# Four-layer graph attention and mixture-of-experts network over batched graphs

A Trainium2 kernel in raw Bass, and a series of changes to it. Each change is traced through the code, then its result is given.

The kernel takes the graphs in groups of four (`GB = 4`, `T = 512` tokens) and passes each group through graph attention `g0`, expert layer `p0`/`f0`, graph attention `g1` and expert layer `p1`/`f1`. Each compute engine's block runs its own pieces in the sequence of `ORDER`, while `LAG` sets `f0`, `g1` and `p1` one group and `f1` two groups behind `g0`. PE writes matmuls and transposes into eight PSUM tensors of [128, 512] fp32; Scalar and Vector evacuate them, and Pool normalises, adds the first residual and keeps held copies of `x1`, `x3` and the mask. Most semaphores count once per group or chunk: a consumer of a per-group count waits for `g + 1`, and `earlier` waits for an earlier group's readers before a buffer is reused. A setup phase loads and splits the weights, fills constants on Pool and releases the main pieces through `fills_done`, `setup_ready` and `picked`.

## The inputs

The reference program's inputs, by name, type and shape:

~~~text
x: float32 [128, 128, 128]
adj: int32 [128, 128, 128]
L0_gnn_W: float32 [128, 128]
L0_gnn_a: float32 [256, 1]
L0_ffn_router_w: float32 [32, 128]
L0_ffn_router_b: float32 [32]
L0_ffn_W1: float32 [32, 128, 32]
L0_ffn_b1: float32 [32, 32]
L0_ffn_W2: float32 [32, 32, 128]
L0_ffn_b2: float32 [32, 128]
L1_gnn_W: float32 [128, 128]
L1_gnn_a: float32 [2, 128]
L1_gnn_bias: float32 [128]
L1_ffn_router_w1: float32 [128, 64]
L1_ffn_router_b1: float32 [64]
L1_ffn_router_w2: float32 [64, 6]
L1_ffn_router_b2: float32 [6]
L1_ffn_expert_w1: float32 [6, 128, 128]
L1_ffn_expert_b1: float32 [6, 128]
L1_ffn_expert_w2: float32 [6, 128, 128]
L1_ffn_expert_b2: float32 [6, 128]
L1_ffn_expert_w3: float32 [6, 128, 128]
L1_ffn_expert_b3: float32 [6, 128]
~~~

## The kernel

This version passes the check below. Parts that the changes do not touch are left out, as marked.

~~~python
from contextlib import ExitStack
import concourse.bass as bass
from concourse import mybir
F32 = mybir.dt.float32
F32R = mybir.dt.float32r
BF16 = mybir.dt.bfloat16
I32 = mybir.dt.int32
ALU = mybir.AluOpType
ACT = mybir.ActivationFunctionType
AX_X = mybir.AxisListType.X
NEG_BIG = -9000000000000000.0
SLOPE = 0.2
EPS = 1e-5
UNSELECTED = -1e30
LAG = {"g0": 0, "p0": 0, "f0": 1, "g1": 1, "p1": 1, "f1": 2}
DEPTH = max(LAG.values())
ORDER = [
    ("f0", "hold"), ("g1", "hold"), ("f1", "hold"),
    ("f0", "chunk0"), ("g0", "norm"), ("f0", "chunk1"), ("g0", "flip"), ("f0", "chunk2"),
     ("g0", "project"), ("f0", "chunk3"), ("g0", "row"), ("f0", "chunk4"), ("g0", "scores"),
     ("f0", "chunk5"), ("g0", "softmax"), ("f0", "chunk6"), ("g0", "flip_probs"), ("f0", "chunk7"),
     ("g0", "mix"), ("f0", "chunk8"), ("p0", "norm"), ("f0", "chunk9"), ("f0", "tail"),
     ("f1", "up0"), ("p0", "flip"), ("f1", "up1"), ("g1", "norm"), ("f1", "mid0"), ("p0", "route"),
     ("f1", "up2"), ("p0", "spread"), ("f1", "mid1"), ("g1", "flip"), ("f1", "down0"),
     ("g1", "project"), ("f1", "up3"), ("f1", "mid2"), ("g1", "row"), ("f1", "down1"),
     ("g1", "scores"), ("f1", "up4"), ("f1", "mid3"), ("g1", "softmax"), ("f1", "down2"),
     ("f1", "up5"), ("g1", "flip_probs"), ("f1", "mid4"), ("f1", "down3"), ("g1", "mix"),
     ("f1", "mid5"), ("p1", "norm"), ("f1", "down4"), ("p1", "flip"), ("f1", "down5"),
     ("p1", "hidden"), ("f1", "tail"), ("p1", "route"), ("p1", "spread")]
class Named:
    def __init__(self, **things):
        self.__dict__.update(things)
def four_layer_kernel(nc, x, adj, g0_w, g0_w_turned, g0_a, g1_w, g1_w_turned, g1_a, g1_bias,
                      f0_router, f0_router_b, f0_w1, f0_b1, f0_w2, f0_b2,
                      f1_router1, f1_router1_b, f1_router2, f1_router2_b,
                      f1_w1, f1_b1, f1_w2, f1_b2, f1_w3, f1_b3,
                      eye, rank0, rank1, gate_pick, out):
    B, N, D = x.shape
    P = 128
    assert N == P and D == P
    GB = 4
    T = GB * N
    GROUPS = B // GB
    E0 = f0_router.shape[1]
    CH = f0_w1.shape[1] // P
    R1 = f1_router1.shape[1]
    E1 = f1_router2.shape[1]
    KR = 32
    REP = P // KR
    PARTS = 3
    ctx = ExitStack()
    with ctx:
        def sb(name, shape, dt=F32):
            return ctx.enter_context(nc.sbuf_tensor(name, shape, dt))
        def sem(name):
            return ctx.enter_context(nc.semaphore(name))
        hid_bank = [ctx.enter_context(nc.psum_tensor(f"hid_bank{i}", [P, T], F32)) for i in range(3)]
        out_bank = ctx.enter_context(nc.psum_tensor("out_bank", [P, T], F32))
        gate_bank = ctx.enter_context(nc.psum_tensor("gate_bank", [P, T], F32))
        flip_bank = ctx.enter_context(nc.psum_tensor("flip_bank", [P, T], F32))
        score_bank = ctx.enter_context(nc.psum_tensor("score_bank", [P, T], F32))
        value_bank = ctx.enter_context(nc.psum_tensor("value_bank", [P, T], F32))
# ... lines 63 to 67 left out
        eps_sb = sb("eps_sb", [P, GB])
        one_sb = sb("one_sb", [P, 1])
        rank0_sb = sb("rank0_sb", [P, E0])
        rank1_sb = sb("rank1_sb", [P, E1])
# ... lines 72 to 81 left out
        split_sources = {
            "w1_f0": (CH * P, f0_w1), "w2_f0": (CH * P, f0_w2.rearrange("(c p) d -> p c d", p=P)),
            "rt1": (R1, f1_router1), "w1_f1": (E1 * P, f1_w1), "w2_f1": (E1 * P, f1_w2),
            "w3_f1": (E1 * P, f1_w3)}
        raw, hi, lo = {}, {}, {}
        for name, (cols, _) in split_sources.items():
            raw[name] = sb(f"{name}_raw", [P, cols])
            hi[name] = sb(f"{name}_hi", [P, cols], F32R)
            lo[name] = sb(f"{name}_lo", [P, cols], F32R)
        bias_raw = {"b1_f0": sb("b1_f0_raw", [P, CH * P]), "b2_f0": sb("b2_f0_raw", [P, D]),
                    "b3_f1": sb("b3_f1_raw", [P, D])}
        bias16 = {"b1_f0": sb("b1_f0_16", [P, CH * P], BF16), "b2_f0": sb("b2_f0_16", [P, D], BF16),
                  "b3_f1": sb("b3_f1_16", [P, D], BF16)}
        part_tmp = sb("part_tmp", [P, CH * P], BF16)
        x0 = sb("x0", [P, GB, D])
        x1 = sb("x1", [P, GB, D])
        x1_held = sb("x1_held", [P, GB, D])
        x2 = sb("x2", [P, GB, D])
        x2_bias = sb("x2_bias", [P, GB, D])
        x3 = sb("x3", [P, GB, D])
        x3_held = sb("x3_held", [P, GB, D])
        x4 = sb("x4", [P, GB, D])
        adj_sb = sb("adj_sb", [P, GB, N], I32)
        norm = {}
        for k, src in (("g0", x0), ("p0", x1), ("g1", x2), ("p1", x3)):
            norm[k] = Named(
                src=src, stats=sb(f"{k}_stats", [P, GB, 6]), mean_var=sb(f"{k}_mean_var", [P, GB, 2]),
                var_eps=sb(f"{k}_var_eps", [P, GB]), rstd=sb(f"{k}_rstd", [P, GB]),
                normed=sb(f"{k}_normed", [P, GB, D]),
                **{s: sem(f"{k}_{s}") for s in ("stats_done", "var_ready", "eps_added", "rstd_ready",
                                                "normed_ready", "flipped")})
        gnn = {}
        for k, w, w_turned, a in (("g0", g0_w, g0_w_turned, g0_a), ("g1", g1_w, g1_w_turned, g1_a)):
            gnn[k] = Named(
                w_dram=w, w_turned_dram=w_turned, a_dram=a,
                w=sb(f"{k}_w", [P, D]),
                w_turned=sb(f"{k}_w_turned", [P, D]),
                a=sb(f"{k}_a", [P, 2]),
                score_w=sb(f"{k}_score_w", [P, 2]),
                masked=sb(f"{k}_masked", [P, T], BF16),
                normed_t=sb(f"{k}_normed_t", [P, T]),
                values=sb(f"{k}_values", [P, T]),
                src_dst=sb(f"{k}_src_dst", [P, GB, 2]),
                rest1=sb(f"{k}_rest1", [P, GB]), rest2=sb(f"{k}_rest2", [P, GB]),
                dst_parts=sb(f"{k}_dst_parts", [P, GB, KR], BF16),
                dst_rows=sb(f"{k}_dst_rows", [KR, T], BF16),
                scores=sb(f"{k}_scores", [P, GB, N]), leaky=sb(f"{k}_leaky", [P, GB, N]),
                neg_max=sb(f"{k}_neg_max", [P, GB]), neg_leaky_max=sb(f"{k}_neg_leaky_max", [P, GB]),
                probs=sb(f"{k}_probs", [P, GB, N]), row_sum=sb(f"{k}_row_sum", [P, GB]),
                row_rcp=sb(f"{k}_row_rcp", [P, GB]), probs_t=sb(f"{k}_probs_t", [P, T]),
                **{s: sem(f"{k}_{s}") for s in (
                    "mask_ready", "normed_t_ready", "src_dst_done", "values_done", "src_dst_ready",
                    "part1_ready", "rest1_ready", "part2_ready", "rest2_ready", "dst_parts_ready",
                    "rows_flipped", "rows_ready", "scores_done", "values_ready", "scores_ready",
                    "neg_max_ready", "neg_leaky_max_ready", "leaky_ready", "probs_ready",
                    "row_rcp_ready", "probs_flipped", "probs_t_ready", "mixed", "x_ready")})
        mixed_relu = sb("mixed_relu", [P, GB, D])
        mixed_relu_ready = sem("mixed_relu_ready")
        x2_bias_ready = sem("x2_bias_ready")
        x1_held_ready = sem("x1_held_ready")
        x3_held_ready = sem("x3_held_ready")
        p0 = Named(
            hi=sb("p0_hi", [P, T], F32R), lo=sb("p0_lo", [P, T], F32R),
            logits=sb("p0_logits", [P, GB, E0]), top=sb("p0_top", [P, GB]),
            at_top=sb("p0_at_top", [P, GB, E0]), ranked=sb("p0_ranked", [P, GB, E0]),
            first=sb("p0_first", [P, GB]), onehot=sb("p0_onehot", [P, GB, REP, E0], BF16),
            spread=sb("p0_spread", [P, T], BF16),
            link=sem("p0_link"), LINKS=5,
            **{s: sem(f"p0_{s}") for s in ("hi_ready", "lo_ready", "logits_done", "onehot_ready",
                                           "spread_flipped", "spread_ready")})
        p1 = Named(
            hi=sb("p1_hi", [P, T], F32R), lo=sb("p1_lo", [P, T], F32R), hidden=sb("p1_hidden", [P, T]),
            t6={s: sb(f"p1_{s}", [P, GB, E1]) for s in (
                "logits", "shifted", "exps", "probs", "at_top", "ranked", "first", "others", "at_second",
                "ranked2", "second", "gate1", "gate2", "gates", "rest1", "rest2")},
            t1={s: sb(f"p1_{s}", [P, GB]) for s in (
                "neg_max", "sum", "rcp", "top", "rank_top", "next", "rank_next", "gap", "exp_gap",
                "gap_sum", "weight1", "weight2")},
            parts=sb("p1_parts", [P, GB, REP, KR], BF16),
            spread=sb("p1_spread", [P, T], BF16),
            link=sem("p1_link"), LINKS=26,
            **{s: sem(f"p1_{s}") for s in (
                "hi_ready", "lo_ready", "hidden_done", "hidden_ready", "logits_done", "shifted_ready",
                "exps_ready", "gap_ready", "exp_gap_ready", "parts_ready", "spread_flipped",
                "spread_ready")})
        f0 = Named(
            hi=[sb(f"f0_hi{i}", [P, T], F32R) for i in range(3)],
            lo=[sb(f"f0_lo{i}", [P, T], F32R) for i in range(3)], sum_t=sb("f0_sum_t", [P, T]),
            **{s: sem(f"f0_{s}") for s in (
                "up_done", "hi_ready", "lo_ready", "down_done", "sum_ready", "sum_flipped", "x_ready")})
        f1 = Named(
            relu1=[sb(f"f1_relu1_{i}", [P, T]) for i in range(2)],
            hi1=[sb(f"f1_hi1_{i}", [P, T], F32R) for i in range(2)],
            lo1=[sb(f"f1_lo1_{i}", [P, T], F32R) for i in range(2)],
            relu2=[sb(f"f1_relu2_{i}", [P, T]) for i in range(2)],
            gated=[sb(f"f1_gated_{i}", [P, T]) for i in range(2)],
            hi2=[sb(f"f1_hi2_{i}", [P, T], F32R) for i in range(2)],
            lo2=[sb(f"f1_lo2_{i}", [P, T], F32R) for i in range(2)],
            sum_t=sb("f1_sum_t", [P, T]),
            **{s: sem(f"f1_{s}") for s in (
                "up_done", "relu1_ready", "hi1_ready", "lo1_ready", "gate_done", "mid_done",
                "relu2_ready", "gated_ready", "hi2_ready", "lo2_ready", "down_done",
                "sum_ready", "sum_flipped", "x_ready")})
        weights_in = sem("weights_in")
        x_in = sem("x_in")
        adj_in = sem("adj_in")
        x_out = sem("x_out")
        fills_done = sem("fills_done")
        hi_split = sem("hi_split")
        setup_link = sem("setup_link")
        picked = sem("picked")
        score_w_done = sem("score_w_done")
        setup_ready = sem("setup_ready")
        plain_loads = [
            (ident, eye), (rank0_sb, rank0), (rank1_sb, rank1), (pick_f32, gate_pick),
            (bias_g1, g1_bias.partition_broadcast(P)), (rt0, f0_router),
# ... lines 198 to 204 left out
        LOADS = 16 * (len(plain_loads) + len(split_sources))
        NSPLIT = len(split_sources)
# ... lines 207 to 209 left out
        def per_graph(tile, b, width=N):
            return tile[:, b * width:(b + 1) * width]
        def flat(tile):
            return tile[:, :, :].rearrange("p b n -> p (b n)")
        def wide(column, width):
            return column[:, :].unsqueeze(2).broadcast_to([P, GB, width])
        def every_graph(row, width):
            return row[:, :].unsqueeze(1).broadcast_to([P, GB, width])
        def nth(g, i, n):
            return g * n + (i + 1)
        def earlier(eng, signal, g, back=1, i=0, n=1):
            if not isinstance(g, int) or g >= back:
                eng.wait_ge(signal, nth(g - back, i, n))
        def ahead(g, by):
            return min(g + by + 1, GROUPS) if isinstance(g, int) else g + by + 1
        def apart(eng):
            eng.wait_ge(fills_done, 1)
        def run(eng, pieces):
# ... lines 228 to 240 left out
        def _(sp):
# ... lines 242 to 262 left out
                store(g - 3)
                load_next(g)
            for g in range(GROUPS - 3, GROUPS):
                store(g)
            sp.wait_ge(x_out, 16 * GROUPS)
        @block.gpsimd
        def _(pool):
            nc.gpsimd.memset(ones16[:, :], 1.0)
            nc.gpsimd.memset(minus_half[:, :], -0.5)
            nc.gpsimd.memset(eps_sb[:, :], EPS)
            nc.gpsimd.memset(one_sb[:, :], 1.0)
            nc.gpsimd.memset(p1.parts[:, :, :, :], 0.0)
            for k in ("g0", "g1"):
                nc.gpsimd.memset(gnn[k].dst_parts[:, :, :], 0.0)
            nc.gpsimd.memset(bias16["b2_f0"][:, :], 0.0)
            nc.gpsimd.memset(bias16["b3_f1"][:, :], 0.0)
            nc.gpsimd.memset(bias16["b1_f0"][:, :], 0.0).then_inc(fills_done, 1)
            pool.wait_ge(fills_done, 1)
            pool.wait_ge(setup_ready, 1)
            for r in range(PARTS):
                v = bias16["b1_f0"][KR * r:KR * (r + 1), :].rearrange("p (e h) -> p e h", e=E0)
                nc.gpsimd.affine_select(out=v, in_=v, compare_op=ALU.is_equal,
                                        fill=UNSELECTED if r == 0 else 0.0, base=0,
                                        pattern=[[-1, E0], [0, CH * P // E0]],
                                        channel_multiplier=1).then_inc(picked, 1)
            pool.wait_ge(picked, PARTS)
            def normalise(k):
                q = norm[k]
                def piece(g):
                    pool.wait_ge(q.var_ready, g + 1)
                    nc.gpsimd.tensor_tensor(q.var_eps[:, :], q.mean_var[:, :, 1], eps_sb[:, :],
                                            ALU.add).then_inc(q.eps_added, 1)
                    pool.wait_ge(q.eps_added, g + 1)
                    nc.gpsimd.tensor_tensor(q.rstd[:, :], q.var_eps[:, :], minus_half[:, :],
                                            ALU.pow).then_inc(q.rstd_ready, 1)
                    apart(pool)
                    pool.wait_ge(q.rstd_ready, g + 1)
                    earlier(pool, q.flipped, g)
                    for b in range(GB):
                        last = nc.gpsimd.tensor_scalar(q.normed[:, b, :], q.src[:, b, :],
                                                       q.mean_var[:, b, 0:1], q.rstd[:, b:b + 1],
                                                       ALU.subtract, ALU.mult)
                    last.then_inc(q.normed_ready, 1)
                    if k == "g1":
                        earlier(pool, gnn["g1"].x_ready, g)
                        nc.gpsimd.tensor_tensor(x2_bias[:, :, :], x2[:, :, :], every_graph(bias_g1, D),
                                                ALU.add).then_inc(x2_bias_ready, 1)
                return piece
            def add_mixed(g):
                pool.wait_ge(mixed_relu_ready, g + 1)
                nc.gpsimd.tensor_tensor(flat(x1), flat(x0), flat(mixed_relu),
                                        ALU.add).then_inc(gnn["g0"].x_ready, 1)
            def hold_x1(g):
                earlier(pool, f0.x_ready, g)
                pool.wait_ge(gnn["g0"].x_ready, g + 1)
                nc.gpsimd.tensor_tensor(flat(x1_held), flat(x1), one_sb[:, :].broadcast_to([P, T]),
                                        ALU.mult).then_inc(x1_held_ready, 1)
            def hold_x3(g):
                earlier(pool, f1.x_ready, g)
                pool.wait_ge(gnn["g1"].x_ready, g + 1)
                nc.gpsimd.tensor_tensor(flat(x3_held), flat(x3), one_sb[:, :].broadcast_to([P, T]),
                                        ALU.mult).then_inc(x3_held_ready, 1)
            def hold_mask(g):
                apart(pool)
                earlier(pool, gnn["g1"].scores_done, g)
                pool.wait_ge(gnn["g0"].mask_ready, g + 1)
                nc.gpsimd.tensor_copy(gnn["g1"].masked[:, :], gnn["g0"].masked[:, :])\
                    .then_inc(gnn["g1"].mask_ready, 1)
            run(pool, {("f1", "hold"): hold_x3, ("f0", "hold"): hold_x1, ("g1", "hold"): hold_mask,
                       ("g0", "norm"): normalise("g0"), ("g0", "mix"): add_mixed,
                       ("p0", "norm"): normalise("p0"), ("g1", "norm"): normalise("g1"),
                       ("p1", "norm"): normalise("p1")})
        @block.scalar
        def _(act):
            act.wait_ge(weights_in, LOADS)
            for name in split_sources:
                nc.scalar.activation(hi[name][:, :], raw[name][:, :], ACT.Copy).then_inc(hi_split, 1)
            def gnn_flip(k):
                q = gnn[k]
                def piece(g):
                    act.wait_ge(norm[k].flipped, g + 1)
                    earlier(act, q.values_done, g)
                    nc.scalar.activation(q.normed_t[:, :], flip_bank[:, :], ACT.Copy)\
                        .then_inc(q.normed_t_ready, 1)
                return piece
            def gnn_project(k):
                q = gnn[k]
                def piece(g):
                    act.wait_ge(q.values_done, g + 1)
                    earlier(act, q.mixed, g)
                    nc.scalar.activation(q.values[:, :], value_bank[:, :], ACT.Copy)\
                        .then_inc(q.values_ready, 1)
# ... lines 355 to 357 left out
                def piece(g):
                    act.wait_ge(q.scores_done, g + 1)
                    act.wait_ge(q.src_dst_ready, g + 1)
                    earlier(act, q.leaky_ready, g)
                    for b in range(GB):
                        last = nc.scalar.activation(q.scores[:, b, :], per_graph(score_bank, b),
                                                    ACT.Identity, bias=q.src_dst[:, b, 0:1])
                    last.then_inc(q.scores_ready, 1)
# ... lines 366 to 368 left out
                def piece(g):
                    act.wait_ge(q.leaky_ready, g + 1)
                    act.wait_ge(q.neg_leaky_max_ready, g + 1)
                    earlier(act, q.probs_flipped, g)
                    earlier(act, q.row_rcp_ready, g)
                    for b in range(GB):
                        last = nc.scalar.activation(q.probs[:, b, :], q.leaky[:, b, :], ACT.Exp,
                                                    bias=q.neg_leaky_max[:, b:b + 1],
                                                    accum_out=q.row_sum[:, b:b + 1])
                    last.then_inc(q.probs_ready, 1)
# ... lines 379 to 388 left out
            def p_flip(k, p, last_read, n):
                def piece(g):
                    act.wait_ge(norm[k].flipped, g + 1)
                    earlier(act, last_read, g, 1, n - 1, n)
                    nc.scalar.activation(p.hi[:, :], flip_bank[:, :], ACT.Copy).then_inc(p.hi_ready, 1)
# ... lines 394 to 403 left out
            def p1_route(g):
                act.wait_ge(p1.shifted_ready, g + 1)
                nc.scalar.activation(flat(p1.t6["exps"]), flat(p1.t6["shifted"]), ACT.Exp)\
                    .then_inc(p1.exps_ready, 1)
                act.wait_ge(p1.gap_ready, g + 1)
# ... lines 409 to 415 left out
                def piece(g):
                    act.wait_ge(f0.up_done, nth(g, c, CH))
                    if c >= 3:
                        act.wait_ge(f0.down_done, nth(g, c - 3, CH))
                    else:
                        earlier(act, f0.down_done, g, 1, CH - 1, CH)
                    nc.scalar.activation(f0.hi[c % 3][:, :], hid_bank[c % 3][:, :], ACT.Relu)\
                        .then_inc(f0.hi_ready, 1)
# ... lines 424 to 452 left out
                def piece(g):
                    act.wait_ge(f1.mid_done, nth(g, e, E1))
                    if e >= 2:
                        act.wait_ge(f1.gated_ready, nth(g, e - 2, E1))
                    else:
                        earlier(act, f1.gated_ready, g, 1, E1 - 2 + e, E1)
                    nc.scalar.activation(f1.relu2[e % 2][:, :], hid_bank[(2 * e + 2) % 3][:, :], ACT.Relu,
                                         bias=b2_f1[:, e:e + 1]).then_inc(f1.relu2_ready, 1)
                return piece
            def f1_down(e):
                def piece(g):
                    if e >= E1 - 2:
                        f1_hi2(e, g)
                return piece
# ... lines 467 to 475 left out
            for k in ("g0", "g1"):
                pieces.update({(k, "flip"): gnn_flip(k), (k, "project"): gnn_project(k),
                               (k, "scores"): gnn_scores(k), (k, "softmax"): gnn_softmax(k)})
            for c in range(CH):
# ... lines 480 to 483 left out
                pieces["f1", f"down{e}"] = f1_down(e)
            run(act, pieces)
        @block.vector
        def _(dve):
            V = nc.vector
            links = [0]
            def link(ins):
                links[0] += 1
                ins.then_inc(setup_link, 1)
                dve.wait_ge(setup_link, links[0])
            dve.wait_ge(weights_in, LOADS)
            V.tensor_copy(ident16[:, :], ident[:, :])
            V.tensor_copy(pick16[:, :, :], pick_f32[:, :, :])
            dve.wait_ge(fills_done, 1)
            for name, full in bias_raw.items():
                width = full.shape[1]
                part, stacked = part_tmp[:, 0:width], bias16[name]
                for r in range(PARTS):
                    link(V.tensor_copy(part, full[:, :]))
                    link(V.tensor_copy(stacked[KR * r:KR * (r + 1), :], part[KR * r:KR * (r + 1), :]))
                    if r < PARTS - 1:
                        link(V.tensor_tensor(full[:, :], full[:, :], part, ALU.subtract))
            for n, name in enumerate(split_sources):
                dve.wait_ge(hi_split, n + 1)
                V.tensor_tensor(lo[name][:, :], raw[name][:, :], hi[name][:, :].bitcast(F32), ALU.subtract)
            dve.wait_ge(score_w_done, 2)
            for n, k in enumerate(("g0", "g1")):
                last = V.tensor_copy(gnn[k].score_w[:, :], value_bank[:, 2 * n:2 * n + 2])
            last.then_inc(setup_ready, 1)
            def stats(k, loaded=None):
                q = norm[k]
                def piece(g):
                    if k == "g0":
                        dve.wait_ge(x_in, 16 * (g + 1))
                    if k == "p0":
                        dve.wait_ge(gnn["g0"].x_ready, g + 1)
                    if k == "g1":
                        dve.wait_ge(f0.x_ready, g + 1)
                    if k == "p1":
                        dve.wait_ge(gnn["g1"].x_ready, g + 1)
                    for b in range(GB):
                        last = V.bn_stats(q.stats[:, b, :], q.src[:, b, :])
                    last.then_inc(q.stats_done, 1)
                    apart(dve)
                    dve.wait_ge(q.stats_done, g + 1)
                    earlier(dve, q.normed_ready, g)
                    for b in range(GB):
                        last = V.bn_aggr(q.mean_var[:, b, :], q.stats[:, b, :])
                    last.then_inc(q.var_ready, 1)
                    if k == "g0":
                        dve.wait_ge(adj_in, 16 * (g + 1))
                        earlier(dve, gnn["g0"].scores_done, g)
                        earlier(dve, gnn["g1"].mask_ready, g)
                        V.tensor_scalar(gnn["g0"].masked[:, :], flat(adj_sb), 0.0, NEG_BIG, ALU.is_le,
                                        ALU.mult).then_inc(gnn["g0"].mask_ready, 1)
                return piece
            def gnn_project(k):
# ... lines 541 to 563 left out
                def piece(g):
                    dve.wait_ge(q.rows_flipped, g + 1)
                    V.tensor_copy(q.dst_rows[:, :], flip16[0:KR, 0:T]).then_inc(q.rows_ready, 1)
                return piece
            def gnn_scores(k):
                q = gnn[k]
                def piece(g):
                    dve.wait_ge(q.scores_ready, g + 1)
                    V.tensor_reduce(q.neg_max[:, :], q.scores[:, :, :], AX_X, ALU.max, negate=True)\
                        .then_inc(q.neg_max_ready, 1)
                    V.scalar_tensor_tensor(flat(q.leaky), flat(q.scores), SLOPE, flat(q.scores),
                                           ALU.mult, ALU.max).then_inc(q.leaky_ready, 1)
                    dve.wait_ge(q.neg_max_ready, g + 1)
                    V.scalar_tensor_tensor(q.neg_leaky_max[:, :], q.neg_max[:, :], SLOPE, q.neg_max[:, :],
                                           ALU.mult, ALU.min).then_inc(q.neg_leaky_max_ready, 1)
                return piece
            def gnn_flip_probs(k):
                q = gnn[k]
                def piece(g):
                    dve.wait_ge(q.probs_ready, g + 1)
                    if k == "g0":
                        earlier(dve, mixed_relu_ready, g)
                    V.reciprocal(q.row_rcp[:, :], q.row_sum[:, :]).then_inc(q.row_rcp_ready, 1)
                    dve.wait_ge(q.probs_flipped, g + 1)
                    earlier(dve, q.mixed, g)
                    V.tensor_copy(q.probs_t[:, :], flip_bank[:, :]).then_inc(q.probs_t_ready, 1)
                return piece
            def g1_mix(g):
# ... lines 592 to 594 left out
                dve.wait_ge(q.row_rcp_ready, g + 1)
                earlier(dve, norm["p1"].normed_ready, g)
                earlier(dve, x3_held_ready, g)
                for b in range(GB):
                    last = V.scalar_tensor_tensor(x3[:, b, :], per_graph(value_bank, b),
                                                  q.row_rcp[:, b:b + 1], x2_bias[:, b, :],
                                                  ALU.mult, ALU.add)
                last.then_inc(q.x_ready, 1)
            def p_flip(p):
                def piece(g):
                    dve.wait_ge(p.hi_ready, g + 1)
                    V.tensor_tensor(p.lo[:, :], flip_bank[:, :], p.hi[:, :].bitcast(F32),
                                    ALU.subtract).then_inc(p.lo_ready, 1)
# ... lines 608 to 615 left out
            def p0_route(g):
# ... lines 617 to 624 left out
                step(V.tensor_tensor(p0.ranked[:, :, :], p0.at_top[:, :, :], every_graph(rank0_sb, E0),
                                     ALU.mult))
                step(V.tensor_reduce(p0.first[:, :], p0.ranked[:, :, :], AX_X, ALU.max))
                assert n[0] == p0.LINKS
                earlier(dve, p0.spread_flipped, g)
                V.tensor_tensor(
                    p0.onehot[:, :, :, :],
                    p0.ranked[:, :, :].unsqueeze(2).broadcast_to([P, GB, REP, E0]),
                    p0.first[:, :].unsqueeze(2).unsqueeze(3).broadcast_to([P, GB, REP, E0]),
                    ALU.is_equal).then_inc(p0.onehot_ready, 1)
            def p1_route(g):
# ... lines 636 to 638 left out
                def full(name):
                    return a[name][:, :, :]
                def per_token(name):
                    return wide(c[name], E1)
# ... lines 643 to 651 left out
                step(V.reciprocal(c["rcp"][:, :], c["sum"][:, :]))
                step(V.tensor_tensor(full("probs"), full("exps"), per_token("rcp"), ALU.mult))
                step(V.tensor_reduce(c["top"][:, :], full("probs"), AX_X, ALU.max))
                step(V.tensor_tensor(full("at_top"), full("probs"), per_token("top"), ALU.is_equal))
                step(V.tensor_tensor(full("ranked"), full("at_top"), rank, ALU.mult))
                step(V.tensor_reduce(c["rank_top"][:, :], full("ranked"), AX_X, ALU.max))
                step(V.tensor_tensor(full("first"), full("ranked"), per_token("rank_top"), ALU.is_equal))
                step(V.scalar_tensor_tensor(full("others"), full("first"), -4.0, full("probs"), ALU.mult,
                                            ALU.add))
                step(V.tensor_reduce(c["next"][:, :], full("others"), AX_X, ALU.max))
                V.tensor_tensor(c["gap"][:, :], c["next"][:, :], c["top"][:, :], ALU.subtract)\
                    .then_inc(p1.gap_ready, 1)
                step(V.tensor_tensor(full("at_second"), full("others"), per_token("next"), ALU.is_equal))
                step(V.tensor_tensor(full("ranked2"), full("at_second"), rank, ALU.mult))
                step(V.tensor_reduce(c["rank_next"][:, :], full("ranked2"), AX_X, ALU.max))
                step(V.tensor_tensor(full("second"), full("ranked2"), per_token("rank_next"),
# ... lines 668 to 671 left out
                step(V.tensor_tensor(c["weight2"][:, :], c["exp_gap"][:, :], c["weight1"][:, :],
                                     ALU.mult))
                step(V.tensor_tensor(full("gate1"), full("first"), per_token("weight1"), ALU.mult))
                step(V.tensor_tensor(full("gate2"), full("second"), per_token("weight2"), ALU.mult))
                step(V.tensor_tensor(full("gates"), full("gate1"), full("gate2"), ALU.add))
                earlier(dve, p1.spread_flipped, g)
                v = p1.parts[:, :, :, 0:E1 * PARTS].rearrange("p b r (e k) -> p b r e k", k=PARTS)
                def replicas(name):
                    return a[name][:, :, :].unsqueeze(2).broadcast_to([P, GB, REP, E1])
                step(V.tensor_copy(v[:, :, :, :, 0], replicas("gates")))
                step(V.tensor_tensor(full("rest1"), full("gates"), v[:, :, 0, :, 0], ALU.subtract))
# ... lines 683 to 687 left out
                def piece(g):
                    dve.wait_ge(f0.hi_ready, nth(g, c, CH))
                    V.scalar_tensor_tensor(f0.lo[c % 3][:, :], hid_bank[c % 3][:, :], 0.0,
                                           f0.hi[c % 3][:, :].bitcast(F32), ALU.max,
                                           ALU.subtract).then_inc(f0.lo_ready, 1)
                return piece
            def f0_tail(g):
                dve.wait_ge(f0.sum_flipped, g + 1)
                dve.wait_ge(x1_held_ready, g + 1)
                earlier(dve, norm["g1"].normed_ready, g)
                earlier(dve, x2_bias_ready, g)
                V.tensor_tensor(flat(x2), flat(x1_held), gate_bank[:, :], ALU.add).then_inc(f0.x_ready, 1)
            def f1_lo1(e, g):
                dve.wait_ge(f1.relu1_ready, nth(g, e, E1))
# ... lines 702 to 711 left out
                def piece(g):
                    if e >= 2:
                        f1_lo2(e - 2, g)
                    f1_lo1(e, g)
                return piece
            def f1_mid(e):
                def piece(g):
                    dve.wait_ge(f1.relu2_ready, nth(g, e, E1))
                    dve.wait_ge(f1.gate_done, nth(g, e, E1))
                    V.tensor_tensor(f1.gated[e % 2][:, :], f1.relu2[e % 2][:, :], gate_bank[:, :],
                                    ALU.mult).then_inc(f1.gated_ready, 1)
                return piece
            def f1_down(e):
                def piece(g):
                    if e >= E1 - 2:
                        f1_lo2(e, g)
                return piece
            def f1_tail(g):
                dve.wait_ge(f1.sum_flipped, g + 1)
                dve.wait_ge(x3_held_ready, g + 1)
                if not isinstance(g, int) or g >= 1:
                    dve.wait_ge(x_out, 16 * g)
                V.tensor_tensor(flat(x4), flat(x3_held), gate_bank[:, :], ALU.add).then_inc(f1.x_ready, 1)
            pieces = {("g1", "mix"): g1_mix, ("p0", "flip"): p_flip(p0), ("p1", "flip"): p_flip(p1),
                      ("p0", "route"): p0_route, ("p1", "route"): p1_route,
                      ("f0", "tail"): f0_tail, ("f1", "tail"): f1_tail}
            for k in norm:
                pieces[k, "norm"] = stats(k)
            for k in ("g0", "g1"):
                pieces.update({(k, "project"): gnn_project(k), (k, "row"): gnn_row(k),
                               (k, "scores"): gnn_scores(k), (k, "flip_probs"): gnn_flip_probs(k)})
            for c in range(CH):
# ... lines 744 to 750 left out
        def _(pe):
            M = nc.tensor.matmul
# ... lines 753 to 756 left out
            def columns(n):
                return slice(n * P, (n + 1) * P)
            pe.wait_ge(weights_in, LOADS)
            for n, k in enumerate(("g0", "g1")):
                M(value_bank[:, 2 * n:2 * n + 2], gnn[k].w_turned[:, :], gnn[k].a[:, :], start=True,
                  stop=True).then_inc(score_w_done, 1)
            pe.wait_ge(setup_ready, 1)
            pe.wait_ge(picked, PARTS)
            def flip(k, free):
                q = norm[k]
                def piece(g):
                    pe.wait_ge(q.normed_ready, g + 1)
                    free(g)
                    for b in range(GB):
                        last = nc.tensor.transpose(per_graph(flip_bank, b), q.normed[:, b, :], ident[:, :])
                    last.then_inc(q.flipped, 1)
# ... lines 773 to 779 left out
            def no_wait(g):
                pass
            def gnn_project(k):
                q = gnn[k]
                def piece(g):
                    pe.wait_ge(q.normed_t_ready, g + 1)
                    for b in range(GB):
                        last = M(score_bank[:, 2 * b:2 * b + 2], per_graph(q.normed_t, b),
                                 q.score_w[:, :], start=True, stop=True)
                    last.then_inc(q.src_dst_done, 1)
                    for b in range(GB):
                        last = M(per_graph(value_bank, b), per_graph(q.normed_t, b), q.w[:, :],
                                 start=True, stop=True)
                    last.then_inc(q.values_done, 1)
# ... lines 794 to 796 left out
                def piece(g):
                    pe.wait_ge(q.dst_parts_ready, g + 1)
                    for b in range(GB):
                        last = nc.tensor.transpose(flip16[0:KR, b * N:(b + 1) * N], q.dst_parts[:, b, :],
                                                   ident16[:, :])
                    last.then_inc(q.rows_flipped, 1)
# ... lines 803 to 805 left out
                def piece(g):
                    pe.wait_ge(q.mask_ready, g + 1)
                    pe.wait_ge(q.rows_ready, g + 1)
                    M(score_bank[:, :], ident16[:, :], q.masked[:, :], start=True, stop=False)
                    M(score_bank[:, :], ones16[:, :], q.dst_rows[:, :], start=False, stop=True)\
                        .then_inc(q.scores_done, 1)
# ... lines 812 to 814 left out
                def piece(g):
                    pe.wait_ge(q.probs_ready, g + 1)
                    for b in range(GB):
                        last = nc.tensor.transpose(per_graph(flip_bank, b), q.probs[:, b, :], ident[:, :])
                    last.then_inc(q.probs_flipped, 1)
# ... lines 820 to 822 left out
                def piece(g):
                    pe.wait_ge(q.probs_t_ready, g + 1)
                    pe.wait_ge(q.values_ready, g + 1)
                    for b in range(GB):
                        last = M(per_graph(value_bank, b), per_graph(q.probs_t, b), per_graph(q.values, b),
                                 start=True, stop=True)
                    last.then_inc(q.mixed, 1)
# ... lines 830 to 882 left out
                def piece(g):
                    pe.wait_ge(f.sum_ready, g + 1)
                    if f is f0:
                        earlier(pe, f1.x_ready, g, 2)
                    for b in range(GB):
                        last = nc.tensor.transpose(per_graph(gate_bank, b), per_graph(f.sum_t, b),
                                                   ident[:, :])
                    last.then_inc(f.sum_flipped, 1)
                return piece
            def f1_up(e):
                def piece(g):
                    if e == 0:
                        pe.wait_ge(p1.spread_ready, g + 1)
                    three(hid_bank[max(0, 2 * e - 1) % 3], "w1_f1", columns(e), p1.hi, p1.lo, True, True)\
                        .then_inc(f1.up_done, 1)
                return piece
            def f1_mid(e):
                def piece(g):
                    if e == 0:
                        pe.wait_ge(f0.x_ready, ahead(g, 1))
                    else:
                        pe.wait_ge(f1.gated_ready, nth(g, e - 1, E1))
                    M(gate_bank[:, :], pick16[:, e, :], p1.spread[:, :], start=True, stop=True)\
                        .then_inc(f1.gate_done, 1)
                    pe.wait_ge(f1.lo1_ready, nth(g, e, E1))
                    three(hid_bank[(2 * e + 2) % 3], "w2_f1", columns(e), f1.hi1[e % 2], f1.lo1[e % 2],
                          True, True).then_inc(f1.mid_done, 1)
                return piece
            def f1_down(e):
                def piece(g):
                    if e == 0:
                        M(out_bank[:, :], bias16["b3_f1"][:, :], p1.spread[:, :], start=True, stop=False)
                    pe.wait_ge(f1.lo2_ready, nth(g, e, E1))
                    three(out_bank, "w3_f1", columns(e), f1.hi2[e % 2], f1.lo2[e % 2], False,
                          e == E1 - 1).then_inc(f1.down_done, 1)
# ... lines 918 to 923 left out
            for k in ("g0", "g1"):
                pieces.update({(k, "project"): gnn_project(k), (k, "row"): gnn_row(k),
                               (k, "scores"): gnn_scores(k), (k, "flip_probs"): gnn_flip_probs(k),
                               (k, "mix"): gnn_mix(k)})
# ... lines 928 to 934 left out
def kernel(x, adj, L0_gnn_W, L0_gnn_a, L0_ffn_router_w, L0_ffn_router_b, L0_ffn_W1, L0_ffn_b1, L0_ffn_W2,
           L0_ffn_b2, L1_gnn_W, L1_gnn_a, L1_gnn_bias, L1_ffn_router_w1, L1_ffn_router_b1,
           L1_ffn_router_w2, L1_ffn_router_b2, L1_ffn_expert_w1, L1_ffn_expert_b1, L1_ffn_expert_w2,
           L1_ffn_expert_b2, L1_ffn_expert_w3, L1_ffn_expert_b3):
    import numpy as np
    import concourse.bacc as bacc
    from concourse import mybir as mb
    from concourse.bass_utils import run_bass_kernel_spmd
    D = x.shape[2]
    E0, E1, R1 = L0_ffn_router_w.shape[0], L1_ffn_router_w2.shape[1], L1_ffn_router_w1.shape[1]
    REP, KR, PARTS = 4, 32, 3
# ... lines 946 to 949 left out
    def experts_inside(w):
        return w.transpose(1, 0, 2).reshape(w.shape[1], -1)
    pick = np.zeros((128, E1, 128), np.float32)
    for e in range(E1):
        pick[e * PARTS:(e + 1) * PARTS, e, :] = 1.0
    ins = {
        "x": x, "adj": adj,
# ... lines 957 to 960 left out
        "f0_w2": L0_ffn_W2.reshape(-1, D), "f0_b2": np.tile(L0_ffn_b2, (REP, 1)),
# ... lines 962 to 967 left out
        "f1_b3": np.tile(widened(np.repeat(L1_ffn_expert_b3, PARTS, axis=0), (KR, D)), (REP, 1)),
        "eye": np.eye(128, dtype=np.float32),
        "rank0": np.tile(np.arange(E0, 0, -1, dtype=np.float32), (128, 1)),
        "rank1": np.tile(np.arange(E1, 0, -1, dtype=np.float32), (128, 1)),
# ... lines 972 to 975 left out
    for name, a in ins.items():
        arrays[f"in_{name}"] = np.ascontiguousarray(a)
        args.append(nc.dram_tensor(f"in_{name}", a.shape, mb.dt.from_np(a.dtype), kind="ExternalInput").ap())
    args.append(nc.dram_tensor("out_x", x.shape, mb.dt.from_np(x.dtype), kind="ExternalOutput").ap())
# ... lines 980 to 982 left out
~~~

## The check

Each version is built for the chip and then run in the instruction-level simulator with its race detector on. The run must end, and the outputs must be finite and agree with the reference within bounds. A version can fail by a data race (a PSUM bank conflict among them), a semaphore race, a deadlock, NaN or inf, wrong values, a read of memory that it has not written, or a refusal by the build. The simulator fills memory that was never written with NaN and refuses most reads of bytes that still belong to an earlier tile.

## Change 1, to the kernel above

This one passes the check and is taken as given; a later change starts from it.

~~~diff
--- before.py
+++ after.py
@@ -1,4 +1,5 @@
 from contextlib import ExitStack
+from types import SimpleNamespace
 import concourse.bass as bass
 from concourse import mybir
 F32 = mybir.dt.float32
@@ -27,9 +28,6 @@
      ("f1", "up5"), ("g1", "flip_probs"), ("f1", "mid4"), ("f1", "down3"), ("g1", "mix"),
      ("f1", "mid5"), ("p1", "norm"), ("f1", "down4"), ("p1", "flip"), ("f1", "down5"),
      ("p1", "hidden"), ("f1", "tail"), ("p1", "route"), ("p1", "spread")]
-class Named:
-    def __init__(self, **things):
-        self.__dict__.update(things)
 def four_layer_kernel(nc, x, adj, g0_w, g0_w_turned, g0_a, g1_w, g1_w_turned, g1_a, g1_bias,
                       f0_router, f0_router_b, f0_w1, f0_b1, f0_w2, f0_b2,
                       f1_router1, f1_router1_b, f1_router2, f1_router2_b,
@@ -104,7 +102,7 @@
         adj_sb = sb("adj_sb", [P, GB, N], I32)
         norm = {}
         for k, src in (("g0", x0), ("p0", x1), ("g1", x2), ("p1", x3)):
-            norm[k] = Named(
+            norm[k] = SimpleNamespace(
                 src=src, stats=sb(f"{k}_stats", [P, GB, 6]), mean_var=sb(f"{k}_mean_var", [P, GB, 2]),
                 var_eps=sb(f"{k}_var_eps", [P, GB]), rstd=sb(f"{k}_rstd", [P, GB]),
                 normed=sb(f"{k}_normed", [P, GB, D]),
@@ -112,7 +110,7 @@
                                                 "normed_ready", "flipped")})
         gnn = {}
         for k, w, w_turned, a in (("g0", g0_w, g0_w_turned, g0_a), ("g1", g1_w, g1_w_turned, g1_a)):
-            gnn[k] = Named(
+            gnn[k] = SimpleNamespace(
                 w_dram=w, w_turned_dram=w_turned, a_dram=a,
                 w=sb(f"{k}_w", [P, D]),
                 w_turned=sb(f"{k}_w_turned", [P, D]),
@@ -140,7 +138,7 @@
         x2_bias_ready = sem("x2_bias_ready")
         x1_held_ready = sem("x1_held_ready")
         x3_held_ready = sem("x3_held_ready")
-        p0 = Named(
+        p0 = SimpleNamespace(
             hi=sb("p0_hi", [P, T], F32R), lo=sb("p0_lo", [P, T], F32R),
             logits=sb("p0_logits", [P, GB, E0]), top=sb("p0_top", [P, GB]),
             at_top=sb("p0_at_top", [P, GB, E0]), ranked=sb("p0_ranked", [P, GB, E0]),
@@ -149,7 +147,7 @@
             link=sem("p0_link"), LINKS=5,
             **{s: sem(f"p0_{s}") for s in ("hi_ready", "lo_ready", "logits_done", "onehot_ready",
                                            "spread_flipped", "spread_ready")})
-        p1 = Named(
+        p1 = SimpleNamespace(
             hi=sb("p1_hi", [P, T], F32R), lo=sb("p1_lo", [P, T], F32R), hidden=sb("p1_hidden", [P, T]),
             t6={s: sb(f"p1_{s}", [P, GB, E1]) for s in (
                 "logits", "shifted", "exps", "probs", "at_top", "ranked", "first", "others", "at_second",
@@ -164,12 +162,12 @@
                 "hi_ready", "lo_ready", "hidden_done", "hidden_ready", "logits_done", "shifted_ready",
                 "exps_ready", "gap_ready", "exp_gap_ready", "parts_ready", "spread_flipped",
                 "spread_ready")})
-        f0 = Named(
+        f0 = SimpleNamespace(
             hi=[sb(f"f0_hi{i}", [P, T], F32R) for i in range(3)],
             lo=[sb(f"f0_lo{i}", [P, T], F32R) for i in range(3)], sum_t=sb("f0_sum_t", [P, T]),
             **{s: sem(f"f0_{s}") for s in (
                 "up_done", "hi_ready", "lo_ready", "down_done", "sum_ready", "sum_flipped", "x_ready")})
-        f1 = Named(
+        f1 = SimpleNamespace(
             relu1=[sb(f"f1_relu1_{i}", [P, T]) for i in range(2)],
             hi1=[sb(f"f1_hi1_{i}", [P, T], F32R) for i in range(2)],
             lo1=[sb(f"f1_lo1_{i}", [P, T], F32R) for i in range(2)],
@@ -313,15 +311,15 @@
                 nc.gpsimd.tensor_tensor(flat(x1), flat(x0), flat(mixed_relu),
                                         ALU.add).then_inc(gnn["g0"].x_ready, 1)
             def hold_x1(g):
+                apart(pool)
                 earlier(pool, f0.x_ready, g)
                 pool.wait_ge(gnn["g0"].x_ready, g + 1)
-                nc.gpsimd.tensor_tensor(flat(x1_held), flat(x1), one_sb[:, :].broadcast_to([P, T]),
-                                        ALU.mult).then_inc(x1_held_ready, 1)
+                nc.gpsimd.tensor_copy(flat(x1_held), flat(x1)).then_inc(x1_held_ready, 1)
             def hold_x3(g):
+                apart(pool)
                 earlier(pool, f1.x_ready, g)
                 pool.wait_ge(gnn["g1"].x_ready, g + 1)
-                nc.gpsimd.tensor_tensor(flat(x3_held), flat(x3), one_sb[:, :].broadcast_to([P, T]),
-                                        ALU.mult).then_inc(x3_held_ready, 1)
+                nc.gpsimd.tensor_copy(flat(x3_held), flat(x3)).then_inc(x3_held_ready, 1)
             def hold_mask(g):
                 apart(pool)
                 earlier(pool, gnn["g1"].scores_done, g)
~~~

## Change 2, on top of change 1

~~~diff
--- before.py
+++ after.py
@@ -316,10 +316,10 @@
                 pool.wait_ge(gnn["g0"].x_ready, g + 1)
                 nc.gpsimd.tensor_copy(flat(x1_held), flat(x1)).then_inc(x1_held_ready, 1)
             def hold_x3(g):
-                apart(pool)
                 earlier(pool, f1.x_ready, g)
                 pool.wait_ge(gnn["g1"].x_ready, g + 1)
-                nc.gpsimd.tensor_copy(flat(x3_held), flat(x3)).then_inc(x3_held_ready, 1)
+                nc.gpsimd.tensor_tensor(flat(x3_held), flat(x3), one_sb[:, :].broadcast_to([P, T]),
+                                        ALU.mult).then_inc(x3_held_ready, 1)
             def hold_mask(g):
                 apart(pool)
                 earlier(pool, gnn["g1"].scores_done, g)
~~~

The change makes `hold_x3` multiply `x3` by a broadcast `one_sb` instead of copying it, drops its `apart(pool)` call, and leaves `hold_x1` a copy. Two things are to be checked: whether the waits on `f1.x_ready` and `gnn["g1"].x_ready` alone order the accesses to `x3_held` and `x3`, and whether the memset of `one_sb` has completed before `hold_x3` reads it.

DVE's `g1_mix` writes `x3` in four instructions, and the last increments `gnn["g1"].x_ready`; `hold_x3` waits for g + 1, so group g is complete when it is read. Before the next rewrite, `earlier(dve, x3_held_ready, g)` in `g1_mix` waits for g, the completion of `hold_x3` for group g - 1. On the other buffer, `f1_tail` reads `x3_held` and increments `f1.x_ready`, and from g = 1 `earlier(pool, f1.x_ready, g)` waits for that read. The dropped `apart(pool)` waited only for `fills_done` at 1, a count reached in setup, so it ordered none of these accesses.

The memset of `one_sb` is the fourth of ten on Pool; the tenth carries `.then_inc(fills_done, 1)`, followed by `pool.wait_ge(fills_done, 1)`. The Trainium skill, "GPSIMD Engine Reference", says that a core starts its next instruction after finishing its share of the last, and that completion needs all eight cores. The fourth memset has therefore landed. `broadcast_to([P, T])` gives 512 columns, as `flat(x3)` has, and a product with 1.0 leaves each value unchanged.

Verdict: it passes the check.

Result: the version passed the check.

## Change 3, to the kernel above

~~~diff
--- before.py
+++ after.py
@@ -313,10 +313,10 @@
                 nc.gpsimd.tensor_tensor(flat(x1), flat(x0), flat(mixed_relu),
                                         ALU.add).then_inc(gnn["g0"].x_ready, 1)
             def hold_x1(g):
+                apart(pool)
                 earlier(pool, f0.x_ready, g)
                 pool.wait_ge(gnn["g0"].x_ready, g + 1)
-                nc.gpsimd.tensor_tensor(flat(x1_held), flat(x1), one_sb[:, :].broadcast_to([P, T]),
-                                        ALU.mult).then_inc(x1_held_ready, 1)
+                nc.gpsimd.tensor_copy(flat(x1_held), flat(x1)).then_inc(x1_held_ready, 1)
             def hold_x3(g):
                 earlier(pool, f1.x_ready, g)
                 pool.wait_ge(gnn["g1"].x_ready, g + 1)
~~~

The change makes `hold_x1` copy `x1` into `x1_held` with `tensor_copy` after an added `apart(pool)`, while `hold_x3` keeps its multiply by `one_sb`. Two things are to be checked: whether the copy reads `x1` after `add_mixed` completes for that group and before it writes the next, and whether `f0_tail` has finished with `x1_held` before the copy overwrites it.

`add_mixed` writes all of `x1` in one Pool instruction that increments `gnn["g0"].x_ready`, and the copy waits for g + 1, so group g is complete when it is read. `LAG` sets `f0` one group behind `g0`, and `ORDER` lists `("f0", "hold")` before `("g0", "mix")`: the copy of group g is queued ahead of `add_mixed` for g + 1. In that gap `normalise("g0")` waits for `q.eps_added`, and since each Q7 core takes its instructions in turn, the completion of that add means the copy is done on every core. The next write of `x1` comes after the read.

`f0_tail` waits for `x1_held_ready` at g + 1, reads `flat(x1_held)` and increments `f0.x_ready` once per group. For g of 1 or more, `earlier(pool, f0.x_ready, g)` waits for g, so the read of group g - 1 has ended before the copy writes. The added `apart(pool)` asks for `fills_done` at 1, already reached in setup. Both operands of the copy are [128, 512] fp32, so `x1_held` receives `x1` exactly.

Verdict: it passes the check.

Result: the version passed the check.

## Change 4, on top of change 2

~~~diff
--- before.py
+++ after.py
@@ -283,7 +283,6 @@
                                         fill=UNSELECTED if r == 0 else 0.0, base=0,
                                         pattern=[[-1, E0], [0, CH * P // E0]],
                                         channel_multiplier=1).then_inc(picked, 1)
-            pool.wait_ge(picked, PARTS)
             def normalise(k):
                 q = norm[k]
                 def piece(g):
@@ -311,10 +310,10 @@
                 nc.gpsimd.tensor_tensor(flat(x1), flat(x0), flat(mixed_relu),
                                         ALU.add).then_inc(gnn["g0"].x_ready, 1)
             def hold_x1(g):
-                apart(pool)
                 earlier(pool, f0.x_ready, g)
                 pool.wait_ge(gnn["g0"].x_ready, g + 1)
-                nc.gpsimd.tensor_copy(flat(x1_held), flat(x1)).then_inc(x1_held_ready, 1)
+                nc.gpsimd.tensor_tensor(flat(x1_held), flat(x1), one_sb[:, :].broadcast_to([P, T]),
+                                        ALU.mult).then_inc(x1_held_ready, 1)
             def hold_x3(g):
                 earlier(pool, f1.x_ready, g)
                 pool.wait_ge(gnn["g1"].x_ready, g + 1)
@@ -504,8 +503,8 @@
             for n, name in enumerate(split_sources):
                 dve.wait_ge(hi_split, n + 1)
                 V.tensor_tensor(lo[name][:, :], raw[name][:, :], hi[name][:, :].bitcast(F32), ALU.subtract)
-            dve.wait_ge(score_w_done, 2)
             for n, k in enumerate(("g0", "g1")):
+                dve.wait_ge(score_w_done, n + 1)
                 last = V.tensor_copy(gnn[k].score_w[:, :], value_bank[:, 2 * n:2 * n + 2])
             last.then_inc(setup_ready, 1)
             def stats(k, loaded=None):
~~~

The change removes the gpsimd wait on `picked`, makes `hold_x1` a multiply by `one_sb` without `apart(pool)`, and waits on `score_w_done` per copy, not once for both. Two things are to be checked: whether the first `score_w` copy's read of `value_bank` is kept apart from the second matmul into that bank, and whether `bias16["b1_f0"]` is complete before its readers start.

PE issues its two setup matmuls with no wait between them: n = 0 writes `value_bank[:, 0:2]`, n = 1 writes `value_bank[:, 2:4]`, each with `.then_inc(score_w_done, 1)`. `value_bank` is [128, 512] fp32, 2,048 bytes per partition, one bank. At n = 0 DVE waits for a count of 1, which says only that the first matmul ended. Its copy can read columns 0-1 while PE still writes columns 2-3 of that bank on the same partitions. The Trainium skill, "PSUM — Partial Sum Buffer", states that two engines on one bank and quadrant collide even at disjoint columns, with corrupted reads, so a chip is harmed too.

`bias16["b1_f0"]` is safe for PE: three selects raise `picked` to 3, and PE keeps `pe.wait_ge(picked, PARTS)`. On Pool no printed instruction after the selects touches `bias16["b1_f0"]`. The selects also come later than the race: they follow `pool.wait_ge(setup_ready, 1)`, raised by the second `score_w` copy.

Verdict: it fails with a data race.

Result: the version failed with a data race.

~~~text
PsumBankConflict: PSUM bank conflict (core 0): DVE READ(value_bank) and the earlier PE WRITE(value_bank) both use PSUM bank 7, partitions 0-31, and nothing orders them: the earlier instruction is PE instruction #2 and engine DVE is only synchronized with PE instructions through #1. Two engines may not access one 2048-byte PSUM bank within the same 32-partition quadrant at the same time, reads included and whether or not their bytes overlap (here partitions 0-127 on PE and 0-127 on DVE): the bank is one single-ported RAM per partition and the hardware does not arbitrate. On trn2 the NEFF runs to completion and NRT reports TRAINIUM_NC_ERROR_TYPE_PSUM_COLLISION (NRT_EXEC_COMPLETED_WITH_ERR, code 1004), a colliding read can return corrupted data and a colliding Activation or DVE write is mostly dropped; measured for every pairing of a PE write, an Activation read or write and a DVE read or write in one block, clean across quadrants and across banks. Order the two with a semaphore wait, or put them on different banks. (neuron-cc's scheduler fences such pairs, in a pass concourse does not run; Tile serializes the accesses to each PSUM bank.)
[cut]
~~~
